# A change to a kernel

A Trainium2 kernel in raw Bass. Each change is traced through the code before it is run; then its result is given, and at the end why.

## The inputs

From the reference program:

~~~python
kernel_name = 'mk_prb_d1_jaxref_r8_5d4ddb'
_drawn_inputs = setup_inputs
def setup_inputs(seed: int=0):
    np.random.seed(seed)
    _w = jnp.asarray
    def _L0_attn_setup():
        import jax, jax.numpy as jnp
        import numpy as np
        B, S, D = (2, 256, 128)
        H, DH = (16, 64)
        SCALE = DH ** (-0.5)
        key = jax.random.key(seed)
        ks = jax.random.split(key, 5)
        def w(k, shape):
            return jax.random.normal(k, shape, dtype=jnp.float32) * 0.02
        return {'x': jax.random.normal(ks[0], (B, S, D), dtype=jnp.float32), 'Wq': w(ks[1], (D, H * DH)), 'Wk': w(ks[2], (D, H * DH)), 'Wv': w(ks[3], (D, H * DH)), 'Wo': w(ks[4], (H * DH, D)), 'bo': jnp.zeros((D,), dtype=jnp.float32)}
    _L0_attn_in = _L0_attn_setup()
    def _L0_ffn_setup():
        import jax, jax.numpy as jnp
        import numpy as np
        B, T, D, E = (4, 128, 128, 8)
        HD = 4 * D
        key = jax.random.key(seed)
        k1, k2, k3, k4 = jax.random.split(key, 4)
        std = 0.5 * D ** (-0.5)
        bound = 3.0 ** 0.5 * std
        x = jax.random.normal(k1, (B, T, D), dtype=jnp.float32)
        router_w = jax.random.normal(k2, (E, D), dtype=jnp.float32) * 0.02
        expert_fc = jax.random.uniform(k3, (E, D, HD), dtype=jnp.float32, minval=-bound, maxval=bound)
        expert_proj = jax.random.normal(k4, (E, D, HD), dtype=jnp.float32) * 0.02
        return {'x': x, 'router_w': router_w, 'expert_fc': expert_fc, 'expert_proj': expert_proj}
    _L0_ffn_in = _L0_ffn_setup()
    _d = {'L0_attn_x': _L0_attn_in['x'], 'L0_attn_Wq': _L0_attn_in['Wq'], 'L0_attn_Wk': _L0_attn_in['Wk'], 'L0_attn_Wv': _L0_attn_in['Wv'], 'L0_attn_Wo': _L0_attn_in['Wo'], 'L0_attn_bo': _L0_attn_in['bo'], 'L0_ffn_router_w': _L0_ffn_in['router_w'], 'L0_ffn_expert_fc': _L0_ffn_in['expert_fc'], 'L0_ffn_expert_proj': _L0_ffn_in['expert_proj']}
    _x0 = _d['L0_attn_x']
    _d['L0_attn_x'] = jax.random.normal(jax.random.fold_in(jax.random.key(seed), 1), (1, 2048, 128), dtype=_x0.dtype)
    del _x0
    return _d
def setup_inputs(seed=0):
    import zlib
    import numpy as np
    out = dict(_drawn_inputs(seed))
    spreads = {'L0_attn_bo': (0.0, 0.316)}
    factors = {'L0_attn_Wq': 8.0, 'L0_attn_Wk': 8.0, 'L0_attn_Wv': 8.0, 'L0_attn_Wo': 8.0}
    for name, (base, spread) in spreads.items():
        noise = np.random.default_rng([zlib.crc32(name.encode()), seed]).standard_normal(out[name].shape)
        drawn = base * np.exp(spread * noise) if base else spread * noise
        out[name] = jnp.asarray(drawn.astype(out[name].dtype))
    for name, factor in factors.items():
        out[name] = (out[name] * factor).astype(out[name].dtype)
    return out
~~~

## The kernel

This version passes the check below. Parts that the changes do not touch are left out, as marked.

~~~python
from contextlib import ExitStack
import numpy as np
import concourse.bass as bass
from concourse import mybir
F32 = mybir.dt.float32
F32R = mybir.dt.float32r
U32 = mybir.dt.uint32
I32 = mybir.dt.int32
ALU = mybir.AluOpType
ACT = mybir.ActivationFunctionType
AX = mybir.AxisListType
S, D, H, DH = 2048, 128, 16, 64
E, HD = 8, 512
P = 128
NT = S // P
QB = 512
JB = S // QB
TB = QB // P
PAIRS = H // 2
NB = PAIRS * JB
NC = HD // P
SCALE = DH ** -0.5
EPS = 1e-5
class Lin:
    def __init__(self, off, coef=0, i=None):
        self.off, self.coef, self.i = off, (coef if i is not None else 0), i
    def __add__(self, k):
        return Lin(self.off + k, self.coef, self.i)
    def __sub__(self, k):
        return self + (-k)
    def __floordiv__(self, k):
        assert self.coef % k == 0
        return Lin(self.off // k, self.coef // k, self.i)
    def __mod__(self, k):
        assert self.coef % k == 0
        return self.off % k
    def place(self, a, r=0):
        v = a * self.off + r
        return v if self.i is None else self.i * (a * self.coef) + v
    def times(self, a, r=0):
        assert self.i is None or a * self.off + r >= 1
        return self.place(a, r)
def wait(eng, sem, value):
    if isinstance(value, int) and value <= 0:
        return
    eng.wait_ge(sem, value)
def address(eng, value):
    return value if isinstance(value, int) else eng.snap(value)
LEAD = 8
UNITS = 2 * TB * JB
SLOTS = 6
BATCH = 4
AT_DEN, AT_KV, AT_Q, AT_WO, AT_NM, AT_T = 4, (1, 9), 7, 11, 11, 12
# ... lines 54 to 63 left out
def layer(nc, x, wq, wk, wv, wo, bo, router_wT, fc, projT, out):
    with ExitStack() as ctx:
        def sb(name, shape, dt=F32):
            return ctx.enter_context(nc.sbuf_tensor(name, shape, dt))
        def sem(name):
            return ctx.enter_context(nc.semaphore(name))
        def bank(name, n=1):
            return ctx.enter_context(nc.psum_tensor(name, [P, n * QB], F32))
        Y = sb("Y", [P, NT, D])
        xT, xhi, xlo = sb("xT", [P, S]), sb("xhi", [P, S], F32R), sb("xlo", [P, S], F32R)
        ident, ones = sb("ident", [P, P]), sb("ones", [P, P])
        own = [slice(0, DH), slice(DH, P)]
        other = [slice(DH, P), slice(0, DH)]
        maxrow = [slice(DH, DH + 1), slice(0, 1)]
        K1, K2 = ([[sb(f"{n}_{k}{h}", [P, S], F32R) for h in range(2)] for k in range(2)] for n in ("K1", "K2"))
        Q1, Q2 = ([[sb(f"{n}_{k}{h}", [P, QB], F32R) for h in range(2)] for k in range(JB)] for n in ("Q1", "Q2"))
        V = [sb(f"V{k}", [P, NT, P]) for k in range(2)]
        qhi, qlo, khi, klo = (sb(n, [P, QB], F32R) for n in ("qhi", "qlo", "khi", "klo"))
# ... lines 82 to 85 left out
        EX = [[sb(f"ex{h}{k}", [P, QB]) for k in range(SLOTS)] for h in range(2)]
        acc = [[sb(f"acc{h}{k}", [P, QB]) for k in range(2)] for h in range(2)]
# ... lines 88 to 105 left out
        past = up[:, 0:TILES * E].rearrange("p (r e) -> p r e", e=E)
        sorted_x = nc.dram_tensor("sorted_x", (TILES * P, D), F32, kind="Internal").ap()
        sorted_y = nc.dram_tensor("sorted_y", (TILES * P, D), F32, kind="Internal").ap()
        osb, rd = sb("osb", [P, QB]), sb("rd", [P, QB])
# ... lines 110 to 117 stand in the diff
        a_e, a_o, a_q, a_k, a_w, a_v, a_nm, a_den = (
            [sem("a_e0"), sem("a_e1")], *(sem(f"a_{n}") for n in ("o", "q", "k", "w", "v", "nm", "den")))
# ... lines 120 to 126 stand in the diff
        a_q0 = sem("a_q0")
        t_lg, t_rk, v_r, v_mask, v_slot, v_own, d_sort = (
            sem(n_) for n_ in ("t_lg", "t_rk", "v_r", "v_mask", "v_slot", "v_own", "d_sort"))
        d_tile, t_tok, t_up, t_down, a_tok, a_up, a_res, g_hid, d_res, d_back, v_back = (
            sem(n_) for n_ in ("d_tile", "t_tok", "t_up", "t_down", "a_tok", "a_up", "a_res", "g_hid", "d_res",
                               "d_back", "v_back"))
        d_q, d_nm = ([sem(f"d_{n}{k}") for k in range(JB)] for n in ("q", "nm"))
        d_k, d_w, d_wo = ([sem(f"d_{n}{k}") for k in range(2)] for n in ("k", "w", "wo"))
        d_k0 = [sem(f"d_k0{c}") for c in range(JB)]
        d_q0 = sem("d_q0_")
        v_on = sem("v_on")
        d_out = sem("d_out")
        QD, KD = 6 * 16, 6 * 16
        def unit(n, kt, h):
            g = UNITS + 2 * kt + h + LEAD
            return n + g // UNITS, g % UNITS
# ... lines 143 to 159 left out
        def q_jobs(n, kt):
            if n.i is None and n.off == 0:
                return [Lin(2)] * (kt == AT_Q2) + [Lin(3)] * (kt == AT_WO)
            return [n + 3] * (kt == AT_Q and before(n, NB - 3))
        def schedule(eng, first, block, last):
            first()
            block(Lin(0))
            for n in range(1, NB):
                block(Lin(n))
            last()
        def before(n, limit):
# ... lines 171 to 180 stand in the diff
            wait(eng, d_k[pair % 2], (pair // 2).times(JB * KD, JB * KD))
        def chunk(a, j):
            return a[:, j * TB:(j + 1) * TB, :]
        def over(a, n):
# ... lines 185 to 189 left out
        with nc.Block() as block:
            @block.sync
            def _(sp):
                def load_w(pair):
                    k, cols = pair % 2, bass.ds(address(sp, pair.place(P)), P)
                    wait(sp, t_v, pair.times(JB, -JB))
                    for n, w in enumerate((wq, wk, wv)):
                        sp.dma_start(wraw[k][:, n, :], w[:, cols]).then_inc(d_w[k], 16)
                def load_wo(pair):
                    rows = bass.ds(address(sp, pair.place(P)), P)
                    if pair.i is not None or pair.off:
                        wait(sp, t_wo, pair.times(JB, 1 - JB))
                    sp.dma_start(wo_s[pair % 2][:, :], wo[rows, :]).then_inc(d_wo[pair % 2], 16)
                def copy(dst, src, s):
                    sp.dma_start(dst.bitcast(F32), src.bitcast(F32)).then_inc(s, 16)
                def spread_q(m):
                    k = m % JB
                    wait(sp, v_q, m.times(1, 1))
                    for h in range(2):
                        copy(Q1[k][h][own[h], :], qhi[own[h], :], d_q[k])
                        copy(Q2[k][h][own[h], :], qhi[own[h], :], d_q[k])
# ... lines 211 to 224 stand in the diff
                    sp.wait_ge(v_q, 1)
                    for h in range(2):
                        copy(Q1[0][h][other[h], :], qlo[own[h], :], d_q0)
# ... lines 228 to 234 stand in the diff
                    e = sp.value_load(owner_i[0:1, bass.ds(r.place(1), 1)], min_val=0, max_val=E - 1)
                    sp.dma_start(tok[:, :], sorted_x[bass.ds(r.place(P), P), :]).then_inc(d_tile, 16)
                    sp.dma_start(w1[:, :], fc[bass.ds(e, 1), :, :].rearrange("e d h -> d (e h)")).then_inc(d_tile, 16)
                    sp.dma_start(w2[:, :, :], projT[bass.ds(e, 1), :, :].rearrange("e (c p) d -> p (e c) d", p=P))\
                      .then_inc(d_tile, 16)
                def store_tile(r):
                    wait(sp, a_res, r.times(1, 1))
                    sp.dma_start(sorted_y[bass.ds(r.place(P), P), :], res[:, :]).then_inc(d_res, 16)
                def first():
                    xv = x.rearrange("o (t p) d -> p (o t) d", p=P)
                    for j in range(JB):
                        sp.dma_start(chunk(Y, j), chunk(xv, j)).then_inc(d_x[j], 16)
                    load_w(Lin(0))
                    sp.dma_start(rw[:, :], router_wT).then_inc(d_c, 16)
                    sp.dma_start(bob[:, :], bo.rearrange("(o d) -> o d", o=1).to_broadcast([P, D])).then_inc(d_c, 16)
                    for c in range(JB):
# ... lines 251 to 256 stand in the diff
                    sp.wait_ge(a_q0, 1)
# ... lines 258 to 264 stand in the diff
                    sp.dma_start(sorted_x.rearrange("(r p) d -> p r d", p=P), under(res[:, :], TILES)).then_inc(d_res, 16)
                    place_max(Lin(0))
                def one(n):
                    pair = n // JB
# ... lines 269 to 285 left out
                    if n.off == TILE0 - 1:
                        sp.wait_ge(d_sort, 16 * NT)
                        sp.wait_ge(v_own, 1)
                        load_tile(Lin(0))
                    if before(n, NB - 1):
                        place_max(n + 1)
                def last():
                    ov = out.rearrange("o (t p) d -> p (o t) d", p=P)
                    for j in range(JB - 1):
                        sp.wait_ge(v_y, NB - JB + j + 1)
                        sp.wait_ge(v_back, j + 1)
                        sp.dma_start(chunk(ov, j), chunk(Y, j)).then_inc(d_out, 16)
                    for q in range(TB):
                        k = NT - TB + q
                        sp.wait_ge(v_y, NB + q)
                        sp.dma_start(ov[:, k:k + 1, :], Y[:, k:k + 1, :]).then_inc(d_out, 16)
                    sp.wait_ge(d_out, 16 * (JB - 1 + TB))
                schedule(sp, first, one, last)
            @block.gpsimd
            def _(pool):
                def add(n, kt, h):
                    a, done = acc[h][n % 2], sums[h][n % 2]
                    wait(pool, a_e[h], n.times(NT, kt + 1))
                    if kt == 1:
                        src = EX[h][0]
# ... lines 311 to 313 left out
                    pool.tensor_tensor(a[:, :], src[:, :], EX[h][ex_slot(kt)][:, :], ALU.add).then_inc(done, 1)
                def normalise(n):
                    wait(pool, v_rd, n.times(2, 2))
                    wait(pool, a_o, n.times(1, 1))
                    pool.tensor_tensor(on[:, :], osb[:, :], rd[:, :], ALU.mult).then_inc(g_on, 1)
                def square(r):
                    wait(pool, a_up, r.times(1, 1))
                    pool.tensor_tensor(hid[:, :], up[:, :], up[:, :], ALU.mult).then_inc(g_hid, 1)
                def indexed(k):
                    return bass.IndirectOffsetOnAxis(ap=slot[:, k:k + 1], axis=0)
                def low_x(j):
# ... lines 325 to 330 stand in the diff
                    for k in ks:
                        pool.indirect_dma_start(sorted_x, indexed(k), xn[:, k, :], None).then_inc(d_sort, 16)
                def fetch_results(ks):
                    pool.wait_ge(d_res, 16 * (TILES + 1))
# ... lines 335 to 337 left out
                def first():
                    pool.memset(res[:, :], 0.0).then_inc(g_i, 1)
                    pool.memset(eps[:, :], EPS).then_inc(g_i, 1)
                    pool.memset(ident[:, :], 0.0).then_inc(g_i, 1)
                    pool.wait_ge(g_i, 3)
                    pool.affine_select(out=ident[:, :], in_=ident[:, :], compare_op=ALU.not_equal, fill=1.0,
                                       base=0, pattern=[[-1, P]], channel_multiplier=1).then_inc(g_i, 1)
                    pool.memset(ones[:, :], 1.0).then_inc(g_i, 1)
                    pool.wait_ge(g_i, 5)
                    pool.affine_select(out=before_p[:, :], in_=ones[:, :], compare_op=ALU.is_gt, fill=0.0,
                                       base=0, pattern=[[1, P]], channel_multiplier=-1)
                    pool.memset(one_e[:, :], 1.0)
                    pool.memset(gate[:, :, 1:NT], 1.0)
                    pool.memset(gate[:, :, 0:1], 0.0)
                    for a, n, step, base in ((falling, E, -1, E), (tokens_in, NT, P, 0), (tile_no, TILES, 1, 0)):
                        ins = pool.iota(a[:, :], [[step, n]], base=base, channel_multiplier=0,
# ... lines 354 to 374 stand in the diff
                        pool.tensor_tensor(chunk(Y, j), chunk(Y, j), under(bob[:, :], TB), ALU.add).then_inc(g_y, 1)
                def one(n):
                    for kt in range(1, NT):
                        if kt == AT_ON and not (n.i is None and n.off == 0):
# ... lines 379 to 390 left out
            def _(act):
                def exps(n, kt):
                    for h in range(2):
# ... lines 394 to 398 left out
                        act.activation(EX[h][ex_slot(kt)][:, :], SB[in_ring(2 * kt + h)][:, :], ACT.Exp).then_inc(a_e[h], 1)
                def split_w(pair):
                    k = pair % 2
                    wait(act, d_w[k], (pair // 2).times(48, 48))
                    wait(act, t_q, pair.times(JB, -JB))
                    act.activation(whi[k][:, :, :], wraw[k][:, 0:2, :], ACT.Copy).then_inc(a_w, 1)
                def high_q(m):
                    wait(act, t_q, m.times(1, 1))
                    q_ready(act, m - 1)
                    act.activation(qhi[:, :], XB[:, :], ACT.Copy, scale=SCALE).then_inc(a_q, 1)
                def kv(kind, pair, c):
                    if kind == "k":
# ... lines 411 to 415 left out
                        act.activation(khi[:, :], XB[:, :], ACT.Copy).then_inc(a_k, 1)
                    else:
# ... lines 418 to 421 left out
                        act.activation(V[pair % 2][:, c * TB:(c + 1) * TB, :].rearrange("p t d -> p (t d)"), XB[:, :],
                                       ACT.Copy).then_inc(a_v, 1)
                def max_rows(m):
# ... lines 425 to 428 left out
                    act.activation(mrow[:, :], XB[0:2 * TB, 0:P], ACT.Copy).then_inc(a_nm, 1)
                def take_o(n):
                    wait(act, t_pv, n.times(NT, NT))
                    act.activation(osb[:, :], OB[:, :], ACT.Copy).then_inc(a_o, 1)
                def take_sums(n):
                    wait(act, t_den, n.times(1, 1))
                    act.activation(rd[:, :], XB[:, :], ACT.Copy).then_inc(a_den, 1)
                def root(j):
                    c = slice(j * TB, (j + 1) * TB)
                    act.wait_ge(v_mv, j + 1)
                    act.activation(std[:, c], mean_var[:, c, 1:2].rearrange("p t o -> p (t o)"), ACT.Sqrt,
                                   bias=eps[:, 0:1]).then_inc(a_std, 1)
                def turned(j):
                    q = slice(j * QB, (j + 1) * QB)
                    act.wait_ge(t_x, j + 1)
                    act.activation(xhi[:, q], TX[j][:, :], ACT.Copy)
                    act.activation(xT[:, q], TX[j][:, :], ACT.Copy).then_inc(a_x, 1)
                def high_k0(c):
# ... lines 447 to 457 stand in the diff
                    for h in range(2):
                        ins = act.activation(Q2[0][h][own[h], :], Q1[0][h][own[h], :], ACT.Copy)
                    ins.then_inc(a_q0, 1)
                def copy_tokens(r):
                    wait(act, t_tok, r.times(1, 1))
                    act.activation(tokT[:, :], XB[:, 0:P], ACT.Copy).then_inc(a_tok, 1)
                def rectify(r):
                    wait(act, t_up, r.times(1, 1))
                    act.activation(up[:, :], XB[:, :], ACT.Relu).then_inc(a_up, 1)
                def take_result(r):
                    wait(act, t_down, r.times(1, 1))
                    wait(act, d_res, r.times(16, 16))
                    act.activation(res[:, :], XB[:, 0:D], ACT.Copy).then_inc(a_res, 1)
# ... lines 471 to 492 stand in the diff
                                kv("v", Lin(0), c)
                            elif kind == "q":
                                high_q(Lin(c))
                    max_rows(Lin(0))
                def one(n):
                    for kt in range(NT):
# ... lines 499 to 508 left out
                        if kt == 0 and n % JB == 0 and before(n, NB - JB):
                            split_w(n // JB + 1)
# ... lines 511 to 517 left out
                            max_rows(n + 1)
                schedule(act, first, one, lambda: take_o(Lin(NB - 1)))
            @block.vector
            def _(dve):
                def maxima(m, i, u=None):
# ... lines 523 to 528 stand in the diff
                    dve.tensor_reduce(nm[:, m % 2, :], mx[:, m % 2, :].rearrange("p (a b) -> p a b", b=JB), AX.X,
                                      ALU.max, negate=True).then_inc(v_nm, 1)
                def add(n, kt):
                    a = acc[0][n % 2]
                    wait(dve, a_e[0], n.times(NT, kt + 1))
                    if kt == 1:
                        src = EX[0][0]
# ... lines 536 to 538 left out
                    dve.tensor_tensor(a[:, :], src[:, :], EX[0][ex_slot(kt)][:, :], ALU.add).then_inc(sums[0][n % 2], 1)
# ... lines 540 to 547 left out
                def low_w(pair):
                    k = pair % 2
                    wait(dve, a_w, pair.times(1, 1))
                    dve.tensor_tensor(wlo[k][:, :, :], wraw[k][:, 0:2, :], whi[k][:, :, :], ALU.subtract).then_inc(v_w, 1)
                def statistics(j):
                    tiles = range(j * TB, (j + 1) * TB)
                    dve.wait_ge(d_x[j], 16)
                    for k in tiles:
                        ins = dve.bn_stats(halves[:, k, :], Y[:, k, :])
                    ins.then_inc(v_half, 1)
                    dve.wait_ge(v_half, j + 1)
                    for k in tiles:
                        ins = dve.bn_aggr(mean_var[:, k, :], halves[:, k, :])
                    ins.then_inc(v_mv, 1)
                def rows(j):
                    c = slice(j * TB, (j + 1) * TB)
                    dve.wait_ge(a_std, j + 1)
                    dve.reciprocal(rstd[:, c], std[:, c]).then_inc(v_rs, 1)
                    dve.wait_ge(v_rs, j + 1)
                    for k in range(j * TB, (j + 1) * TB):
# ... lines 568 to 583 stand in the diff
                def step(ins):
                    routed[0] += 1
                    ins.then_inc(v_r, 1)
                    dve.wait_ge(v_r, routed[0])
                def choose():
                    logit = XB[:, 0:NT * E].rearrange("p (t e) -> p e t", e=E)
                    by_tile = logit.rearrange("p e t -> p t e")
                    dve.wait_ge(t_lg, 1)
                    dve.wait_ge(g_i, 6)
                    step(dve.tensor_reduce(top[:, :], by_tile, AX.X, ALU.max))
                    step(dve.tensor_tensor(pick[:, :, :], logit, under(top[:, :], E), ALU.is_equal))
                    step(dve.tensor_tensor(pick[:, :, :], pick[:, :, :], over(falling[:, :], NT), ALU.mult))
                    step(dve.tensor_reduce(top[:, :], pick[:, :, :].rearrange("p e t -> p t e"), AX.X, ALU.max))
# ... lines 597 to 604 left out
                def count_tokens():
                    earlier = XB[:, 0:NT * E].rearrange("p (e t) -> p e t", e=E)
                    dve.wait_ge(t_rk, 1)
                    step(dve.tensor_copy(total[:, :, :].rearrange("p e t -> p (e t)"), XB[:, NT * E:2 * NT * E]))
# ... lines 609 to 627 left out
                def find_owners():
                    step(dve.tensor_tensor(past[:, :, :], over(tile_no[:, :], E), under(end[:, :], TILES), ALU.is_ge))
                    step(dve.tensor_reduce(owner[:, :], past[:, :, :], AX.X, ALU.add))
# ... lines 631 to 635 left out
                def low_q(m):
                    wait(dve, a_q, m.times(1, 1))
                    dve.scalar_tensor_tensor(out=qlo[:, :], in0=XB[:, :], scalar=SCALE, in1=qhi[:, :],
                                             op0=ALU.mult, op1=ALU.subtract).then_inc(v_q, 1)
                def low_k(pair, c):
                    wait(dve, a_k, pair.times(JB, c + 1))
                    dve.tensor_tensor(klo[:, :], XB[:, :], khi[:, :], ALU.subtract).then_inc(v_k, 1)
                def invert(n, part):
                    cols = slice(part * QB // 2, (part + 1) * QB // 2)
                    wait(dve, a_den, n.times(1, 1))
                    dve.reciprocal(rd[:, cols], rd[:, cols]).then_inc(v_rd, 1)
                def sum_up(n):
                    wait(dve, t_wo, n.times(1, 1))
                    if n.off == NB - 2:
                        dve.wait_ge(v_back, JB)
                    y = Y[:, (n % JB) * TB:(n % JB + 1) * TB, :].rearrange("p t d -> p (t d)")
# ... lines 652 to 675 stand in the diff
                                choose()
                    minus_max(Lin(0))
                    for u in range(LEAD):
                        maxima(Lin(1), u)
                def one(n):
                    start = n.i is None and n.off == 0
                    for kt in range(NT):
                        for h in range(2):
                            m, u = unit(n, kt, h)
                            if before(m, NB):
                                maxima(m, u)
                        if kt == AT_NM and before(n, NB - 1):
                            minus_max(n + 1)
                        if kt in AT_KV and before(n, NB - JB):
                            kind, pair, c = kv_jobs(n)[AT_KV.index(kt)]
                            if kind == "k":
# ... lines 692 to 694 left out
                        if kt == 0 and n % JB == 0 and before(n, NB - JB):
                            low_w(n // JB + 1)
# ... lines 697 to 711 left out
                def last():
                    def cols(q):
                        return slice(q * P, (q + 1) * P)
                    def invert_tile(q):
                        dve.reciprocal(rd[:, cols(q)], XB[:, cols(q)]).then_inc(v_rd, 1)
# ... lines 717 to 738 left out
            def _(pe):
                freed = [None]
                def take_spare(sem_, value):
                    if freed[0]:
                        wait(pe, *freed[0])
                    freed[0] = (sem_, value)
                def turn_x(j):
                    pe.wait_ge(v_xn, j + 1)
                    for k in range(TB):
                        mm = pe.transpose(TX[j][:, k * P:(k + 1) * P], xn[:, j * TB + k, :], ident[:, :])
                    mm.then_inc(t_x, 1)
                def logits(j):
# ... lines 751 to 753 left out
                    for k in range(j * TB, (j + 1) * TB):
                        mm = pe.matmul(XB[:, k * E:(k + 1) * E], xT[:, k * P:(k + 1) * P], rw[:, :], start=True, stop=True)
                    if j == JB - 1:
                        mm.then_inc(t_lg, 1)
                def ranks():
                    take_spare(v_mask, 2)
                    pe.wait_ge(g_i, 6)
# ... lines 761 to 763 left out
                    pe.matmul(XB[:, NT * E:2 * NT * E], ones[:, :], chosen, start=True, stop=True).then_inc(t_rk, 1)
                def turn_tokens(r):
                    take_spare(a_tok, r.times(1, 1))
                    wait(pe, d_tile, r.times(48, 48))
                    pe.transpose(XB[:, 0:P], tok[:, :], ident[:, :]).then_inc(t_tok, 1)
                def expert_up(r):
                    take_spare(a_up, r.times(1, 1))
                    wait(pe, a_tok, r.times(1, 1))
                    for c in range(NC):
                        mm = pe.matmul(XB[:, c * P:(c + 1) * P], w1[:, c * P:(c + 1) * P], tokT[:, :], start=True, stop=True)
                    mm.then_inc(t_up, 1)
                def expert_down(r):
                    take_spare(a_res, r.times(1, 1))
                    wait(pe, g_hid, r.times(1, 1))
                    for c in range(NC):
                        mm = pe.matmul(XB[:, 0:D], hid[:, c * P:(c + 1) * P], w2[:, c, :], start=(c == 0), stop=(c == NC - 1))
                    mm.then_inc(t_down, 1)
                def scores(n, kt, h):
                    par, k, keys = (n // JB) % 2, n % JB, slice(kt * P, (kt + 1) * P)
                    tile = SB[in_ring(2 * kt + h)]
                    m, i = ring_before(n, 2 * kt + h)
                    wait(pe, a_e[i % 2], m.times(NT, i // 2 + 1))
                    if kt == 0 and h == 0:
                        q_ready(pe, n)
# ... lines 788 to 794 stand in the diff
                    h, q, c = u // (TB * JB), u // JB % TB, u % JB
                    par, k = (m // JB) % 2, m % JB
                    m0, i0 = ring_before(m, i)
                    wait(pe, v_m, m0.times(UNITS, i0 + 1))
                    if i == 0 and (m.i is not None or m.off):
                        q_ready(pe, m)
# ... lines 801 to 806 stand in the diff
                    if kt == 0:
                        wait(pe, a_o, n.times(1))
                        wait(pe, a_v, (n // JB).times(JB, JB))
                    for k in range(kt, kt + tiles):
                        for h in (0, 1) if (k - kt) % 2 == 0 else (1, 0):
                            mm = pe.matmul(OB[own[h], :], V[(n // JB) % 2][:, k, own[h]], EX[h][ex_slot(k)][:, :],
                                           start=(k == 0), stop=(k == NT - 1))
                    mm.then_inc(t_pv, tiles)
                def split_product(w, par, c, XB):
                    q = slice(c * QB, (c + 1) * QB)
                    pe.matmul(XB[:, :], whi[par][:, w, :], xhi[:, q], start=True, stop=False)
                    pe.matmul(XB[:, :], wlo[par][:, w, :], xhi[:, q], start=False, stop=False)
                    return pe.matmul(XB[:, :], whi[par][:, w, :], xlo[:, q], start=False, stop=True)
                def make_q(m, bank=XB):
                    if bank is XB:
                        take_spare(v_q, m.times(1, 1))
                    wait(pe, v_w, (m // JB).times(1, 1))
                    split_product(0, (m // JB) % 2, m % JB, bank).then_inc(t_q, 1)
# ... lines 825 to 831 stand in the diff
                        take_spare(a_v, pair.times(JB, c + 1))
                        wait(pe, d_w[pair % 2], (pair // 2).times(48, 48))
                        for k in range(TB):
                            tok = slice((c * TB + k) * P, (c * TB + k + 1) * P)
                            mm = pe.matmul(XB[:, k * P:(k + 1) * P], xT[:, tok], wraw[pair % 2][:, 2, :],
                                           start=True, stop=True)
                        mm.then_inc(t_v, 1)
                def denominators(n):
                    take_spare(a_den, n.times(1, 1))
                    for h in range(2):
                        wait(pe, sums[h][n % 2], added(n, NT - 1))
                    for h in range(2):
                        mm = pe.matmul(XB[own[h], :], ones[:, 0:DH], acc[h][n % 2][:, :], start=True, stop=True)
                    mm.then_inc(t_den, 1)
                def project(n):
                    take_spare(v_y, n.times(1, 1))
                    pair = n // JB
                    wait(pe, g_on, n.times(1, 1))
                    wait(pe, d_wo[pair % 2], (pair // 2).times(16, 16))
                    for q in range(TB):
                        mm = pe.matmul(XB[:, q * P:(q + 1) * P], on[:, q * P:(q + 1) * P], wo_s[pair % 2][:, :],
                                       start=True, stop=True)
                    mm.then_inc(t_wo, 1)
                def turn_max(m):
                    take_spare(a_nm, m.times(1, 1))
                    wait(pe, v_nm, m.times(1, 1))
# ... lines 858 to 888 stand in the diff
                    for kt in range(NT):
                        for h in range(2):
                            scores(n, kt, h)
                            m, u = unit(n, kt, h)
                            if before(m, NB):
                                max_unit(m, u)
# ... lines 895 to 903 left out
                        if kt in AT_KV and before(n, NB - JB):
                            make_kv(*kv_jobs(n)[AT_KV.index(kt)])
                        for m in q_jobs(n, kt):
                            make_q(m)
# ... lines 908 to 920 left out
                def last():
                    times_v(Lin(NB - 1), NT - 1, 1)
                    denominators(Lin(NB - 1))
                    pe.wait_ge(v_m, UNITS * NB)
# ... lines 925 to 929 left out
def kernel(L0_attn_x, L0_attn_Wq, L0_attn_Wk, L0_attn_Wv, L0_attn_Wo, L0_attn_bo, L0_ffn_router_w, L0_ffn_expert_fc,
# ... lines 931 to 934 left out
    ins = {
# ... lines 936 to 939 left out
    ins = {n: np.ascontiguousarray(a) for n, a in ins.items()}
# ... lines 941 to 945 left out
~~~

## The check

Each version is built for the chip and then run in the instruction-level simulator with its race detector on. The run must end, and the outputs must be finite and agree with the reference within bounds. A version can fail by a data race, a semaphore race, a deadlock, NaN or inf, wrong values, a read of memory that it has not written, or a refusal by the build. The simulator fills memory that was never written with NaN and refuses most reads of bytes that still belong to an earlier tile.

## Change 1, to the kernel above

~~~diff
--- before.py
+++ after.py
@@ -110,8 +110,8 @@
         on = osb
         mx, nm = sb("mx", [P, 2, UNITS]), sb("nm", [P, 2, 2 * TB])
         mrow = sb("mrow", [2 * TB, P], F32R)
-        MB = [bank(f"MB{k}") for k in range(3)]
-        SB = [bank(f"SB{k}") for k in range(3)]
+        MB_all, SB_all = bank("MB", 3), bank("SB", 3)
+        MB, SB = ([a[:, k * QB:(k + 1) * QB] for k in range(3)] for a in (MB_all, SB_all))
         OB, XB = bank("OB"), bank("XB")
         t_s, t_m, t_pv, t_q, t_k, t_v, t_den, t_wo, t_nm = (
             sem(f"t_{n}") for n in ("s", "m", "pv", "q", "k", "v", "den", "wo", "nm"))
@@ -120,7 +120,7 @@
         v_m, v_nm, v_q, v_k, v_w, v_rd, v_y = (
             sem(f"v_{n}") for n in ("m", "nm", "q", "k", "w", "rd", "y"))
         sums = [[sem(f"sum{h}_{k}") for k in range(2)] for h in range(2)]
-        g_on, g_c = sem("g_on"), sem("g_c")
+        g_on, g_k0, a_k0, d_one = sem("g_on"), sem("g_k0"), sem("a_k0"), sem("d_one")
         d_x, d_c = [sem(f"d_x{j}") for j in range(JB)], sem("d_c")
         v_half, v_mv, a_std, v_rs, v_xn, t_x, a_x, g_lo, g_y, g_i, g_z = (sem(n_) for n_ in (
             "v_half", "v_mv", "a_std", "v_rs", "v_xn", "t_x", "a_x", "g_lo", "g_y", "g_i", "g_z"))
@@ -171,10 +171,12 @@
             return n.i is not None or n.off < limit
         def q_ready(eng, m):
             wait(eng, d_q[m % JB], (m // JB).times(QD, QD))
-        BETWEEN = {3: ("v", 0), 7: ("v", 1), 11: ("v", 2), 15: ("v", 3), 19: ("q", 1),
-                   21: ("r", 0), 23: ("r", 1), 25: ("r", 2), 27: ("r", 3)}
-        START = [SB[0], SB[1], OB, XB]
-        TX = [MB[0], MB[1], MB[2], SB[2]]
+        BETWEEN = {1: ("v", 0), 3: ("v", 1), 5: ("v", 2), 7: ("v", 3), 8: ("q", 1),
+                   9: ("r", 0), 10: ("r", 1), 11: ("r", 2), 12: ("r", 3)}
+        TX = [SB[0], SB[1], MB[0], MB[1]]
+        START_Q, START = MB[2], [OB, SB[2], MB[2], OB]
+        PAIR = [a[:, 0:2 * QB] for a in (MB_all, SB_all)]
+        EARLY = 3
         ORDER = [r * JB + c for c in range(JB) for r in range(2 * TB)]
         LAST = [SB[0], SB[1], MB[0], MB[1]]
         def k_ready(eng, pair):
@@ -211,14 +213,14 @@
                         copy(Q1[k][h][other[h], :], qlo[own[h], :], d_q[k])
                 def spread_k(pair, c):
                     k, q = pair % 2, slice(c * QB, (c + 1) * QB)
-                    wait(sp, v_k, pair.times(JB, c + 1))
+                    wait(sp, v_k, pair.times(JB, c + 1 - JB))
                     for h in range(2):
                         copy(K1[k][h][own[h], q], khi[own[h], :], d_k[k])
                         copy(K1[k][h][other[h], q], khi[own[h], :], d_k[k])
                         copy(K2[k][h][own[h], q], klo[own[h], :], d_k[k])
                 def spread_k0(c):
                     q = slice(c * QB, (c + 1) * QB)
-                    sp.wait_ge(a_k, c + 1)
+                    sp.wait_ge(a_k0, c + 1)
                     for h in range(2):
                         copy(K1[0][h][other[h], q], K1[0][h][own[h], q], d_k0[c])
                 def spread_q0():
@@ -228,7 +230,7 @@
                 def place_max(m):
                     k = m % JB
                     wait(sp, a_nm, m.times(1, 1))
-                    wait(sp, g_c, 1)
+                    wait(sp, g_z, 4 + 2 * JB)
                     for h in range(2):
                         copy(Q2[k][h][maxrow[h], :], mrow[h * TB:(h + 1) * TB, :], d_nm[k])
                 def load_tile(r):
@@ -251,6 +253,11 @@
                         spread_k0(c)
                         if c == 0:
                             spread_q0()
+                    sp.wait_ge(g_i, 5)
+                    sp.wait_ge(g_z, 4 + 2 * JB)
+                    for h in range(2):
+                        for k in range(2):
+                            sp.dma_start(K2[k][h][maxrow[h], :].bitcast(F32), ones[0:NT, :]).then_inc(d_one, 16)
                     load_w(Lin(1))
                     load_wo(Lin(0))
                     sp.wait_ge(d_q0, 32)
@@ -258,7 +265,7 @@
                     sp.sem_inc(d_q[0], QD)
                     for c in range(JB):
                         sp.wait_ge(d_k0[c], 32)
-                    sp.wait_ge(v_k, JB)
+                    sp.wait_ge(g_k0, 2 * JB)
                     sp.sem_inc(d_k[0], JB * KD)
                     spread_q(Lin(1))
                     sp.wait_ge(g_i, 1)
@@ -325,6 +332,11 @@
                     q = slice(j * QB, (j + 1) * QB)
                     pool.wait_ge(a_x, j + 1)
                     pool.tensor_tensor(xlo[:, q], xT[:, q], xhi[:, q], ALU.subtract).then_inc(g_lo, 1)
+                def low_k0(c):
+                    q = slice(c * QB, (c + 1) * QB)
+                    pool.wait_ge(a_k, c + 1)
+                    for h in range(2):
+                        pool.tensor_tensor(K2[0][h][own[h], q], EX[0][c][own[h], :], K1[0][h][own[h], q], ALU.subtract)                            .then_inc(g_k0, 1)
                 def sort_tokens(ks):
                     pool.wait_ge(v_slot, 1)
                     pool.wait_ge(d_res, 16)
@@ -354,21 +366,33 @@
                                         allow_small_or_imprecise_dtypes=True)
                     ins.then_inc(g_i, 1)
                     pool.wait_ge(g_i, 6)
-                    zeros = [K2[0][h][other[h], :] for h in range(2)]
-                    zeros += [Q2[k][h][other[h], :] for k in range(JB) for h in range(2)]
-                    zeros += [K2[1][h][other[h], :] for h in range(2)]
-                    for k, z in enumerate(zeros):
+                    k_zeros, q_zeros = ([t[h][other[h], :] for t in ts for h in range(2)] for ts in (K2, Q2))
+                    def zero(z):
                         pool.memset(z.bitcast(F32), 0.0).then_inc(g_z, 1)
-                        if k in (3, 5, 7, 9):
-                            pool.wait_ge(g_z, k + 1)
-                            low_x((k - 3) // 2)
-                            pool.wait_ge(g_lo, (k - 1) // 2)
-                    pool.wait_ge(g_z, len(zeros))
-                    for h in range(2):
-                        for k in range(2):
-                            ins = pool.memset(K2[k][h][maxrow[h], :].bitcast(F32), 1.0)
-                    ins.then_inc(g_c, 1)
-                    pool.wait_ge(g_c, 1)
+                    for z in k_zeros[:2] + q_zeros[:2]:
+                        zero(z)
+                    pool.wait_ge(g_z, 4)
+                    low_x(0)
+                    pool.wait_ge(g_lo, 1)
+                    for z in q_zeros[2:4]:
+                        zero(z)
+                    pool.wait_ge(g_z, 6)
+                    low_x(1)
+                    pool.wait_ge(g_lo, 2)
+                    low_k0(0)
+                    pool.wait_ge(g_k0, 2)
+                    low_x(2)
+                    pool.wait_ge(g_lo, 3)
+                    low_k0(1)
+                    pool.wait_ge(g_k0, 4)
+                    low_x(3)
+                    pool.wait_ge(g_lo, 4)
+                    low_k0(2)
+                    low_k0(3)
+                    pool.wait_ge(g_k0, 2 * JB)
+                    for z in q_zeros[4:] + k_zeros[2:]:
+                        zero(z)
+                    pool.wait_ge(g_z, 4 + 2 * JB)
                     pool.wait_ge(d_c, 32)
                     for j in range(JB):
                         pool.wait_ge(v_xn, j + 1)
@@ -447,11 +471,12 @@
                     act.wait_ge(t_k, c + 1)
                     for h in range(2):
                         ins = act.activation(K1[0][h][own[h], c * QB:(c + 1) * QB], START[c][own[h], :], ACT.Copy)
-                    ins.then_inc(a_k, 1)
+                    ins.then_inc(a_k0, 1)
+                    act.activation(EX[0][c][:, :], START[c][:, :], ACT.Copy).then_inc(a_k, 1)
                 def high_q0():
                     act.wait_ge(t_q, 1)
                     for h in range(2):
-                        ins = act.activation(Q1[0][h][own[h], :], SB[0][own[h], :], ACT.Copy, scale=SCALE)
+                        ins = act.activation(Q1[0][h][own[h], :], START_Q[own[h], :], ACT.Copy, scale=SCALE)
                     ins.then_inc(a_q, 1)
                 def copy_q0():
                     act.wait_ge(a_q, 1)
@@ -471,22 +496,22 @@
                 def first():
                     act.wait_ge(g_i, 2)
                     act.activation(up[:, 0:1], eps[:, 0:1], ACT.Sqrt)
-                    for s_ in range(JB + 3):
-                        if s_ < JB:
-                            root(s_)
-                        if s_ == 1:
-                            split_w(Lin(0))
-                        if 2 <= s_ < 4:
-                            turned(s_ - 2)
-                        if s_ == JB:
-                            turned(3)
-                        if s_ >= 3:
-                            high_k0(s_ - 3)
-                        if s_ == 3:
-                            turned(2)
-                            high_q0()
+                    root(0)
+                    split_w(Lin(0))
+                    root(1)
+                    turned(0)
+                    root(2)
+                    turned(1)
+                    root(3)
+                    high_q0()
+                    high_k0(0)
+                    turned(2)
+                    high_k0(1)
+                    turned(3)
+                    high_k0(2)
+                    high_k0(3)
                     copy_q0()
-                    for u in range(UNITS):
+                    for u in range(UNITS // 2):
                         if u in BETWEEN:
                             kind, c = BETWEEN[u]
                             if kind == "v":
@@ -523,6 +548,11 @@
                     u = i if u is None else u
                     wait(dve, t_m, m.times(UNITS, i + 1))
                     dve.tensor_reduce(mx[:, m % 2, u:u + 1], MB[in_ring(i)][:, :], AX.X, ALU.max).then_inc(v_m, 1)
+                def maxima_pair(p):
+                    u = ORDER[2 * p]
+                    dve.wait_ge(t_m, 2 * p + 2)
+                    dve.tensor_reduce(mx[:, 0, u:u + JB + 1:JB], PAIR[p % 2].rearrange("p (a k) -> p a k", a=2), AX.X,
+                                      ALU.max).then_inc(v_m, 2)
                 def minus_max(m):
                     wait(dve, v_m, m.times(UNITS, UNITS))
                     wait(dve, t_nm, m.times(1, -1))
@@ -568,16 +598,10 @@
                         ins = dve.tensor_scalar(xn[:, k, :], Y[:, k, :], mean_var[:, k, 0:1], rstd[:, k:k + 1],
                                                 ALU.subtract, ALU.mult)
                     ins.then_inc(v_xn, 1)
-                def low_k0(c):
-                    q = slice(c * QB, (c + 1) * QB)
-                    dve.wait_ge(a_k, c + 1)
-                    for h in range(2):
-                        ins = dve.tensor_tensor(K2[0][h][own[h], q], START[c][own[h], :], K1[0][h][own[h], q], ALU.subtract)
-                    ins.then_inc(v_k, 1)
                 def low_q0():
                     dve.wait_ge(a_q, 1)
                     for h in range(2):
-                        ins = dve.scalar_tensor_tensor(out=qlo[own[h], :], in0=SB[0][own[h], :], scalar=SCALE,
+                        ins = dve.scalar_tensor_tensor(out=qlo[own[h], :], in0=START_Q[own[h], :], scalar=SCALE,
                                                        in1=Q1[0][h][own[h], :], op0=ALU.mult, op1=ALU.subtract)
                     ins.then_inc(v_q, 1)
                 routed = [0]
@@ -652,24 +676,19 @@
                     dve.tensor_tensor(y, XB[:, :], y, ALU.add).then_inc(v_y, 1)
                 def first():
                     statistics(0)
+                    rows(0)
                     statistics(1)
-                    for s_ in range(1, JB + 3):
-                        if s_ < JB:
-                            rows(s_ - 1)
-                        if s_ == JB - 1:
-                            rows(s_)
-                        if s_ < JB - 1:
-                            statistics(s_ + 1)
-                        if s_ == 1:
-                            low_w(Lin(0))
-                        if s_ >= 3:
-                            low_k0(s_ - 3)
-                        if s_ == 3:
-                            low_q0()
-                    for u in range(UNITS):
-                        maxima(Lin(0), u, ORDER[u])
-                        if u in BETWEEN:
-                            kind, c = BETWEEN[u]
+                    low_w(Lin(0))
+                    statistics(2)
+                    rows(1)
+                    statistics(3)
+                    rows(2)
+                    low_q0()
+                    rows(3)
+                    for p in range(UNITS // 2):
+                        maxima_pair(p)
+                        if p in BETWEEN:
+                            kind, c = BETWEEN[p]
                             if kind == "q":
                                 low_q(Lin(c))
                             elif kind == "r" and c == JB - 1:
@@ -788,7 +807,7 @@
                     pe.matmul(tile[:, :], K1[par][h][:, keys], Q1[k][h][:, :], start=True, stop=False)
                     if kt == 0 and h == 0:
                         wait(pe, d_nm[k], (n // JB).times(32, 32))
-                        wait(pe, g_c, 1)
+                        wait(pe, d_one, 64)
                     pe.matmul(tile[:, :], K2[par][h][:, keys], Q2[k][h][:, :], start=False, stop=True).then_inc(t_s, 1)
                 def max_unit(m, i, u=None):
                     u = i if u is None else u
@@ -801,6 +820,14 @@
                         k_ready(pe, m // JB)
                     pe.matmul(MB[in_ring(i)][:, :], Q1[k][h][:, q * P:(q + 1) * P],
                               K1[par][h][:, c * QB:(c + 1) * QB], start=True, stop=True).then_inc(t_m, 1)
+                def max_pair(p):
+                    wait(pe, v_m, 2 * p - 2)
+                    for a in range(2):
+                        u = ORDER[2 * p + a]
+                        h, q, c = u // (TB * JB), u // JB % TB, u % JB
+                        mm = pe.matmul(PAIR[p % 2][:, a * QB:(a + 1) * QB], Q1[0][h][:, q * P:(q + 1) * P],
+                                       K1[0][h][:, c * QB:(c + 1) * QB], start=True, stop=True)
+                    mm.then_inc(t_m, 2)
                 def times_v(n, kt, tiles):
                     for h in range(2):
                         wait(pe, a_e[h], n.times(NT, kt + tiles))
@@ -825,7 +852,7 @@
                 def make_kv(kind, pair, c, bank=XB):
                     if kind == "k":
                         if bank is XB:
-                            take_spare(v_k, pair.times(JB, c + 1))
+                            take_spare(v_k, pair.times(JB, c + 1 - JB))
                         wait(pe, v_w, pair.times(1, 1))
                         split_product(1, pair % 2, c, bank).then_inc(t_k, 1)
                     else:
@@ -858,31 +885,41 @@
                     pe.transpose(XB[0:2 * TB, 0:P], nm[:, m % 2, :], ident[:, :]).then_inc(t_nm, 1)
                 def first():
                     pe.wait_ge(g_i, 4)
-                    for j in range(JB + 1):
-                        if j < JB:
-                            turn_x(j)
-                        if j == 3:
-                            pe.wait_ge(v_k, 1)
-                            make_q(Lin(0), SB[0])
-                        if j:
-                            pe.wait_ge(g_lo, j)
-                            make_kv("k", Lin(0), j - 1, START[j - 1])
+                    def first_k(c):
+                        pe.wait_ge(g_lo, c + 1)
+                        if c == 2:
+                            pe.wait_ge(v_q, 1)
+                        if c == 3:
+                            pe.wait_ge(a_k, 1)
+                        make_kv("k", Lin(0), c, START[c])
+                    turn_x(0)
+                    turn_x(1)
+                    pe.wait_ge(g_lo, 1)
+                    make_q(Lin(0), START_Q)
+                    first_k(0)
+                    turn_x(2)
+                    first_k(1)
+                    turn_x(3)
+                    first_k(2)
+                    first_k(3)
                     pe.wait_ge(a_x, JB)
                     pe.wait_ge(d_q0, 32)
-                    for u in range(UNITS):
-                        if u % (2 * TB) == 0:
-                            pe.wait_ge(d_k0[u // (2 * TB)], 32)
-                        max_unit(Lin(0), u, ORDER[u])
-                        if u in BETWEEN:
-                            kind, c = BETWEEN[u]
+                    for p in range(UNITS // 2):
+                        if p % TB == 0:
+                            pe.wait_ge(d_k0[p // TB], 32)
+                        max_pair(p)
+                        if p in BETWEEN:
+                            kind, c = BETWEEN[p]
                             if kind == "v":
                                 make_kv("v", Lin(0), c)
                             elif kind == "q":
                                 make_q(Lin(c))
                             else:
                                 logits(c)
+                    for u in range(EARLY):
+                        max_unit(Lin(1), u)
                     turn_max(Lin(0))
-                    for u in range(LEAD):
+                    for u in range(EARLY, LEAD):
                         max_unit(Lin(1), u)
                 def one(n):
                     start = n.i is None and n.off == 0
~~~

### Trace

1. Hunks in order.
 - PSUM: `MB_all`, `SB_all` of three banks each, with `MB[k]`, `SB[k]` as slices.
 - Semaphores: `g_c` goes; `g_k0`, `a_k0`, `d_one` come.
 - `BETWEEN`, `TX`, `START_Q`, `START`, `PAIR`, `EARLY` are new or remapped.
 - SP: `spread_k` waits `v_k` lower by JB, `spread_k0` waits `a_k0`, `place_max` waits `g_z` 12, four DMAs of ones, and `g_k0` 8 before `d_k[0]`.
 - Pool: `low_k0`, reordered memsets.
 - ACT: extra copy to `EX[0][c]`, straight-line start.
 - DVE: `maxima_pair`, `low_k0` removed, new order.
 - PE: `d_one` wait, `max_pair`, `v_k` shift, new start, three early units.

2. PSUM space and names: 3+3+1+1 = 8 banks of 2 KiB, exactly 16 KiB. Each slice is 512 fp32 and the two triples are whole banks, so every slice is one bank. `bank is XB` still compares the unsliced handle; `START_Q` takes the other branch. SBUF does not grow; semaphores grow by two.

3. Start banks. PE writes SB0 (x0), SB1 (x1), MB2 (q), OB (k0), MB0 (x2), SB2 (k1), MB1 (x3), MB2 (k2), OB (k3). MB2 is reused at c=2 after `pe.wait_ge(v_q, 1)`. `low_q0` raises that after its two reads, and it waited `a_q` 1, so ACT's reads are finished too. OB is reused at c=3 after `a_k` 1, raised by the `EX[0][0]` copy, which is the last ACT read of OB. ACT is strict FIFO, so the K1 copies precede it. Both reuses are covered.

4. Could the start deadlock? ACT: root0, split_w, root1, turned0, root2, turned1, root3, high_q0, k0(0), turned2, k0(1), turned3, k0(2), k0(3). DVE: stat0, rows0, stat1, low_w, stat2, rows1, stat3, rows2, low_q0, rows3.
 - root2 needs stat2, which needs `a_w` before it. rows1 needs root1; turned1 needs rows1; rows2 needs root2; root3 needs stat3.
 - high_q0 needs make_q, which needs `g_lo` 1, from turned0. low_q0 then releases rows3.
 - PE `turn_x(2)` needs rows2, placed before low_q0. `turn_x(3)` needs rows3, after it; make_q is already issued.
 - Pool: low_x(1), low_k0(0) (needs `a_k` 1, from t_k 1), low_x(2) (a_x 3), low_k0(1) (a_k 2, from first_k(1), already issued), low_x(3) (a_x 4), low_k0(2), low_k0(3). first_k(2) needs `g_lo` 3 and first_k(3) needs 4; Pool reaches each before it needs that same k.
 No cycle appears.

5. `low_k0` operands: Pool reads `EX[0][c]` and K1, both SBUF, never PSUM, on the same partitions `own[h]` as K2. `a_k` c+1 follows the K1 copies and the EX copy. The fp32 copy of the bank keeps the same difference. Does `exps` in block 0 overwrite `EX[0][0..3]` under Pool? It needs scores, and PE has passed `k_ready` in `max_unit(Lin(1), 0)`: `d_k[0]` 384, incremented by SP only after `sp.wait_ge(g_k0, 2 * JB)`. Two increments per c make 8. Ordered. Whether a router scratch aliases EX stands in left-out lines and is not guessed.

6. Zeros and ones. `k_zeros` has 4, `q_zeros` 8. The memsets run 4, then 2, then 4+2 = 12 = `4 + 2 * JB`. The ones rows lie inside the zeroed `other` halves. SP waits `g_z` 12 and `g_i` 5; the fifth `g_i` is the ones memset (res, eps, ident, select, ones). Source `ones[0:16, :]` is 2048 values, destination `[1, 2048]`. That reshaping is the form `place_max` has, [4,128] into [1,512]. Four DMAs times 16 give 64, and PE waits the full 64, so no partial count is trusted. Later kt and pairs rely on PE order after that wait. `place_max` writes Q2 max rows after `g_z` 12.

7. Maximum pairs. `ORDER[2p]` is r·4+c with r even, and the next is u+4. p=0 gives units 0 and 4, slice 0:5:4. p=6 gives c=1, r=4: 17 and 21. p=15 gives 27 and 31, slice 27:32:4, two columns of 32. The `[P,2,512]` view reduces along k to two results; a single instruction may read several PSUM banks, by the Trainium skill's Advanced Engine Details and Errata. Each matmul stays in one bank.

8. Pair waits. p=0,1: value at most 0, no wait. p=2: `v_m` 2, pair 0 read. p=15: 28, pair 13 read. DVE waits `t_m` 2p+2, from 2 to 32. The first writes to MB0/1 and SB0/1 follow `a_x` 4, past all four `turned`. K1 columns are guarded by `d_k0[c]` 32 for p = 4c..4c+3, whose DMAs followed `a_k0`. Q1[0] is covered by `d_q0`.

9. Interleaved jobs: v at 1,3,5,7, q at 8, r at 9..12, all below 16 and on the same index in PE, ACT and DVE. Could the q job stall? `high_q(1)` waits `d_q[0]`, set by SP after `g_z` 12, the ones DMAs, `d_q0` and `a_q0`. Pool reaches 12 on `g_k0` 8 alone, and copy_q0 precedes ACT's loop. SP later waits `v_q` 2, which comes from DVE at p=8, needing t_m 18 already issued. `choose` at p=12 follows logits(3) at PE p=12; PE pair 15 merely waits for DVE. It moves on.

10. Early units. `max_unit(Lin(1), 0..2)` writes MB banks. Ring bookkeeping lies in left-out lines, but the first of these units waits for one of units 29, 30, 31, so `v_m` at least 30. MB0 needs pair 14 read, which is exactly 30, and MB1 likewise; SB pair 15 does not touch MB. MB2 was last read by ACT's EX copy for c=2: `d_k0[2]` alone would not cover it, since `a_k0` fires before that copy. `k_ready` does, through `g_k0` 8 and `a_k` 4. The same wait covers SB2 and OB for scores and times_v. SB0/1 reads by pair 15 are covered by `v_nm` in turn_max. `q_ready(1)` needs `spread_q(1)`, which SP issues before `place_max(0)`; no cycle with turn_max.

11. Shifted `v_k`: its only printed producer is now `low_k`, from pair 1. pair 1, c 0: wait 1; c 3: 4; pair 7, c 3: 28. `a_k` still counts four from the start, so `low_k`'s 4·pair+c+1 holds, and so does `t_k`. Every printed `v_k` wait is shifted, and no printed `g_c` remains.

12. Forecast: no fault found. The riskiest access is ACT's second read of the START banks after `a_k0`, against PE's reuse of MB2, SB2 and OB; `sp.wait_ge(g_k0, 2 * JB)` with `k_ready` closes it. The remaining doubt lies in aliases and ring lines left out. The version should pass.

Verdict before the run: it passes the check (chance of passing: 84 in 100).

### Result

The version passed the check.

## Why change 1 passed

A near version failed with a data race:

~~~text
RaceCondition: Serialization hazard (Pool instruction with Q7 core 0 writing SBUF partitions 64-79 then Pool instruction with Q7 core 4 writing SBUF partitions 64-79): the earlier instruction is Pool instruction #20 and engine Pool is only synchronized with Pool instructions through #17 when the current instruction issues; two Q7 cores both reading, or both writing, the same 16 SBUF partitions at the same time can corrupt data and hang the Pool engine (seen on trn2 hardware). Make the Pool engine wait for the earlier instruction's completion before it issues the current one.
Earlier instruction:
[cut]
~~~

From that version to this one:

~~~diff
--- before.py
+++ after.py
@@ -266,5 +266,5 @@
                     for c in range(JB):
                         sp.wait_ge(d_k0[c], 32)
-                    sp.wait_ge(g_k0, JB)
+                    sp.wait_ge(g_k0, 2 * JB)
                     sp.sem_inc(d_k[0], JB * KD)
                     spread_q(Lin(1))
@@ -337,6 +337,5 @@
                     pool.wait_ge(a_k, c + 1)
                     for h in range(2):
-                        ins = pool.tensor_tensor(K2[0][h][own[h], q], EX[0][c][own[h], :], K1[0][h][own[h], q], ALU.subtract)
-                    ins.then_inc(g_k0, 1)
+                        pool.tensor_tensor(K2[0][h][own[h], q], EX[0][c][own[h], :], K1[0][h][own[h], q], ALU.subtract)                            .then_inc(g_k0, 1)
                 def sort_tokens(ks):
                     pool.wait_ge(v_slot, 1)
@@ -373,18 +372,26 @@
                     for z in k_zeros[:2] + q_zeros[:2]:
                         zero(z)
+                    pool.wait_ge(g_z, 4)
                     low_x(0)
+                    pool.wait_ge(g_lo, 1)
                     for z in q_zeros[2:4]:
                         zero(z)
+                    pool.wait_ge(g_z, 6)
                     low_x(1)
-                    for z in q_zeros[4:6]:
-                        zero(z)
+                    pool.wait_ge(g_lo, 2)
                     low_k0(0)
+                    pool.wait_ge(g_k0, 2)
                     low_x(2)
+                    pool.wait_ge(g_lo, 3)
                     low_k0(1)
+                    pool.wait_ge(g_k0, 4)
                     low_x(3)
+                    pool.wait_ge(g_lo, 4)
                     low_k0(2)
                     low_k0(3)
-                    for z in q_zeros[6:] + k_zeros[2:]:
+                    pool.wait_ge(g_k0, 2 * JB)
+                    for z in q_zeros[4:] + k_zeros[2:]:
                         zero(z)
+                    pool.wait_ge(g_z, 4 + 2 * JB)
                     pool.wait_ge(d_c, 32)
                     for j in range(JB):
~~~

The riskiest place is Pool's start-up. `other[0]` and `own[1]` start at partition 64, while `low_x` writes all 128 partitions from 0. Counted from the operand's start, core 0 serves partitions 64-79 in the first kind and core 4 serves them in the second. Pool issue order does not hold core 4 back until core 0 has finished.

The near version issued `zero(z)` for four halves and then `low_x(0)` with no wait on `g_z`. Its message names exactly core 0 then core 4, both writing 64-79. The pair is likely the `Q2` memset of `other[0]`, then `low_x(0)`; the operands are not printed.

Here every change of width waits for the preceding completions: `g_i` 6, `g_z` 4, `g_lo` 1, `g_z` 6, `g_lo` 2, `g_k0` 2, `g_lo` 3, `g_k0` 4, `g_lo` 4, and at the end `g_z` 12 before the full-width add into `Y`. Both `low_k0` halves now increment, so the total is 8. Neighbouring half-width writes need no such wait: partitions 0-63 and 64-127 are disjoint, and a repeated half has the same cores.

The same-partition rule comes from the message; the Trainium skill's GPSIMD Engine Reference gives its basis, that consecutive Pool instructions are no barrier between cores.

On a chip. No chip run of this version is shown, and a pass in the simulator leaves that open.

The trace in hindsight. The forecast was right, but no step tested the hazard that broke the near version. Step 4 walked Pool's waits only for deadlock, and step 5 only matched `low_k0` operands by partition; neither asked which core serves partitions 64-79. 

Steps 5 and 10 rest on `k_ready` in `max_unit(Lin(1), 0)`, which stands under the printed `if i == 0 and (m.i is not None or m.off):` and so runs there. A second printed path closes the same point: `q_ready` for block 1 needs `spread_q(Lin(1))`, which SP issues after `sp.wait_ge(g_k0, 2 * JB)`. The ring in step 10 and the aliases in step 5 were unseen. The pass settles those doubts for the simulator.

To carry over. When Pool writes are reordered or interleaved, compare the start partition of each operand with those of all earlier Pool writes not yet waited for, and where the same partitions fall to another Q7 core, require a wait on the earlier instruction's completion or an explicit drain.
